# A change to a kernel

A Trainium2 kernel in raw Bass. Each change is traced through the code before it is run; then its result is given, and at the end why.

## The inputs

From the reference program:

~~~python
kernel_name = 'mk_prb_d1_jaxref_r4_dbcecd'
_drawn_inputs = setup_inputs
def setup_inputs(seed: int=0):
    np.random.seed(seed)
    _w = jnp.asarray
    def _L0_attn_setup():
        import jax, jax.numpy as jnp
        import numpy as np
        B, L, D_IN, D_OUT, H, WIN = (1, 512, 256, 256, 16, 64)
        D_H = D_OUT // H
        key = jax.random.key(seed)
        ks = jax.random.split(key, 5)
        s = 0.02
        return {'x': jax.random.normal(ks[0], (B, L, D_IN), dtype=jnp.float32), 'Wq': jax.random.normal(ks[1], (D_IN, D_OUT), dtype=jnp.float32) * s, 'Wk': jax.random.normal(ks[2], (D_IN, D_OUT), dtype=jnp.float32) * s, 'Wv': jax.random.normal(ks[3], (D_IN, D_OUT), dtype=jnp.float32) * s, 'Wo': jax.random.normal(ks[4], (D_OUT, D_IN), dtype=jnp.float32) * s}
    _L0_attn_in = _L0_attn_setup()
    def _L0_ffn_setup():
        import jax, jax.numpy as jnp
        import numpy as np
        EPS = 1e-06
        LN_EPS = 1e-05
        def _absmean_core(W):
            gamma = jnp.mean(jnp.abs(W)) + EPS
            Ws = W / gamma
            Wq = jnp.sign(Ws) * jnp.minimum(jnp.round(jnp.abs(Ws)), 1.0)
            return (Wq, gamma)
        @jax.custom_vjp
        def absmean(W):
            return _absmean_core(W)[0]
        def _absmean_fwd(W):
            Wq, gamma = _absmean_core(W)
            return (Wq, gamma)
        def _absmean_bwd(gamma, g):
            return (g / gamma,)
        absmean.defvjp(_absmean_fwd, _absmean_bwd)
        def layernorm(x, w, b, eps=LN_EPS):
            mu = jnp.mean(x, axis=-1, keepdims=True)
            var = jnp.mean((x - mu) ** 2, axis=-1, keepdims=True)
            return (x - mu) * jax.lax.rsqrt(var + eps) * w + b
        key = jax.random.key(seed)
        k1, k2, k3 = jax.random.split(key, 3)
        d, h = (256, 1024)
        B, T = (8, 512)
        return {'x': jax.random.normal(k1, (B, T, d), jnp.float32), 'W_fc': jax.random.normal(k2, (h, d), jnp.float32), 'ln_w': jnp.ones((h,), jnp.float32), 'ln_b': jnp.zeros((h,), jnp.float32), 'W_proj': jax.random.normal(k3, (d, h), jnp.float32)}
    _L0_ffn_in = _L0_ffn_setup()
    _d = {'L0_attn_x': _L0_attn_in['x'], 'L0_attn_Wq': _L0_attn_in['Wq'], 'L0_attn_Wk': _L0_attn_in['Wk'], 'L0_attn_Wv': _L0_attn_in['Wv'], 'L0_attn_Wo': _L0_attn_in['Wo'], 'L0_ffn_W_fc': _L0_ffn_in['W_fc'], 'L0_ffn_ln_w': _L0_ffn_in['ln_w'], 'L0_ffn_ln_b': _L0_ffn_in['ln_b'], 'L0_ffn_W_proj': _L0_ffn_in['W_proj']}
    _x0 = _d['L0_attn_x']
    _d['L0_attn_x'] = jax.random.normal(jax.random.fold_in(jax.random.key(seed), 1), (8, 512, 256), dtype=_x0.dtype)
    del _x0
    return _d
def setup_inputs(seed=0):
    import zlib
    import numpy as np
    out = dict(_drawn_inputs(seed))
    spreads = {'L0_ffn_ln_w': (1.0, 0.2), 'L0_ffn_ln_b': (0.0, 0.1)}
    factors = {'L0_attn_Wq': 8.0, 'L0_attn_Wk': 8.0, 'L0_attn_Wv': 8.0, 'L0_attn_Wo': 8.0}
    for name, (base, spread) in spreads.items():
        noise = np.random.default_rng([zlib.crc32(name.encode()), seed]).standard_normal(out[name].shape)
        drawn = base * np.exp(spread * noise) if base else spread * noise
        out[name] = jnp.asarray(drawn.astype(out[name].dtype))
    for name, factor in factors.items():
        out[name] = (out[name] * factor).astype(out[name].dtype)
    return out
~~~

## The kernel

This version passes the check below. Parts that the changes do not touch are left out, as marked.

~~~python
import concourse.bass as bass
from concourse import mybir
from contextlib import ExitStack
def attention_and_ternary_ffn(
    nc: bass.Bass,
    x: bass.AP,
    w_q: bass.AP,
    w_k: bass.AP,
    w_v: bass.AP,
    w_o: bass.AP,
    w_fc: bass.AP,
    ln_w: bass.AP,
# ... lines 13 to 15 left out
):
# ... lines 17 to 23 left out
    P = 128
    NB, L, D = x.shape
    HID = w_fc.shape[1]
    H = 16
    DH = D // H
    W = 64
    NT = L // P
    KD = D // P
    NH = HID // P
    NF = NH // 2
    NJ = L // W
    NP = H // 2
    HALF = NJ // 2
    VC = 2 * DH + 1
# ... lines 38 to 42 left out
    with ctx:
        def sb(name, shape, dt):
# ... lines 45 to 51 stand in the diff
        proj_t = sb("proj_t", [P, NH, D], fp16)
        lnw = sb("lnw", [P, NH], fp32)
        lnb = sb("lnb", [P, NH], fp32)
        lnw_s = sb("lnw_s", [P, NH], fp32)
# ... lines 56 to 63 left out
        attn_scale = sb("attn_scale", [P, 1], fp32)
        crow = sb("crow", [1, 2 * D], fp32)
        csum = sb("csum", [P, 2, D], fp32)
        ident = sb("ident", [P, P], fp32)
        ones = sb("ones", [P, P], fp32)
# ... lines 69 to 72 left out
        bn6 = sb("bn6", [P, NT, 6], fp32)
        mv = sb("mv", [P, NT, 2], fp32)
        veps = sb("veps", [P, NT], fp32)
        rstd = sb("rstd", [P, NT], fp32)
        xn = sb("xn", [P, NT, D], fp32)
        res = sb("res", [P, NT, D], fp32)
        xt_hi = sb("xt_hi", [P, KD, L], fp16)
        xt_lo = sb("xt_lo", [P, KD, L], fp16)
        qk_split = sb("qk_split", [P, 2, KD, 2, L], fp16)
# ... lines 82 to 85 left out
        gel = sb("gel", [P, NT, HID], fp32)
# ... lines 87 to 89 left out
        g_hi = sb("g_hi", [P, NH, L], fp16)
        g_lo = sb("g_lo", [P, NH, L], fp16)
        negmax = sb("negmax", [P, NJ, NP], fp32)
        mt = sb("mt", [4 * NP, 2, 2, P], bf16)
        shift = sb("shift", [P, NJ, NP * P], bf16)
        PB = 3
# ... lines 96 to 99 left out
        proj_t32 = flat[:, 0:2 * NH * D].bitcast(fp32).rearrange("p (k n) -> p k n", k=NH)
# ... lines 101 to 110 left out
        rs2 = sb("rs2", [P, NT], fp32)
        nrm2 = sb("nrm2", [P, NT], fp32)
        y_bufs = sb("y_bufs", [P, 3, NT, D], fp32)
        y_tmp, y_ffn, y_out = y_bufs[:, 0], y_bufs[:, 1], y_bufs[:, 2]
        proj_raw = y_bufs[:, 0:2].rearrange("p a t n -> p (a t) n")
        scratch = nc.dram_tensor("qk_scratch", [2, 2, D, L], fp16, kind="Internal").ap()
# ... lines 117 to 131 stand in the diff
        fc_done = event("fc_done", NF)
        sa_done = event("sa_done", NJ)
        mt_done = event("mt_done", 2)
        gt_done = event("gt_done", NF)
        proj_done = event("proj_done", NT)
        st_done = event("st_done", NJ)
        pv_done = event("pv_done", NJ)
        ct_done = event("ct_done", 2)
        wo_done = event("wo_done", NT)
        xt_hi_ready = event("xt_hi_ready", 1)
        qk_hi_ready = event("qk_hi_ready", 2)
        v_hi_ready = event("v_hi_ready", 1)
# ... lines 144 to 151 stand in the diff
        qk_ready = event("qk_ready", 2)
# ... lines 153 to 167 stand in the diff
        res_ready = event("res_ready", 1)
        rstd_ready = event("rstd_ready", 1)
        rstd2_ready = event("rstd2_ready", 1)
        p_lo_ready = event("p_lo_ready", NJ)
        w_loaded = sem("w_loaded")
        fc_loaded = sem("fc_loaded")
        ln_loaded = sem("ln_loaded")
        pool_const = sem("pool_const")
        consts_ready = sem("consts_ready")
# ... lines 177 to 185 stand in the diff
        scales_ready = sem("scales_ready")
        w_hi_ready = sem("w_hi_ready")
# ... lines 188 to 240 stand in the diff
                    sp.dma_start(scratch[s, part].rearrange("(k p) n -> p k n", p=P),
                                 qk_split[:, s, :, part]).then_inc(*sig(scratch_written[s]))
            def load_stack(b, s):
                wait(sp, b, scratch_written[s], 2)
                for half in range(2):
                    for a in range(2):
                        for c in range(2):
                            r = half * 4 * DH + (a * 2 + c) * DH
                            src = scratch[s, a if s == 0 else c].rearrange("(u d i) n -> u d i n", u=2, d=DH)[half]
                            if s == 0:
                                src = src.rearrange("d i (j q) -> d (i j) q", q=W)
                                dst = q_stack[r:r + DH].rearrange("p i j (u q) -> p (i j) u q", u=2)[:, :, half]
                            else:
                                dst = k_stack[r:r + DH, :, W:]
                            sp.dma_start(dst, src).then_inc(*sig(stacks_loaded))
            def shift_values(b):
                for part, ready in enumerate((v_hi_ready, v_ready)):
                    wait(sp, b, ready, 1)
                    sp.dma_start(v_odd[0:W, part, 1:NT], v_even[W:P, part, 0:NT - 1]).then_inc(*sig(v_shifted))
                    sp.dma_start(v_odd[W:P, part], v_even[0:W, part]).then_inc(*sig(v_shifted))
            def load_shift(b, h):
                wait(sp, b, mt_ready, h + 1)
                for c in range(2):
                    sp.dma_start(shift[W + c:W + c + 1, h * HALF:(h + 1) * HALF, :], mt[:, h, c, :]).then_inc(
                        *sig(shift_loaded[h]))
            def store(b, t):
                wait(sp, b, y_ready, t + 1)
                sp.dma_start(out[b, t * P:(t + 1) * P, :], y_out[:, t]).then_inc(*sig(stored))
            load_x(0)
            for i, w in enumerate((w_q, w_k, w_v, w_o)):
                sp.dma_start(w_raw[:, i], w.rearrange("(k p) n -> p k n", p=P)).then_inc(w_loaded, 16)
            sp.dma_start(lnw[:], ln_w).then_inc(ln_loaded, 16)
# ... lines 273 to 319 stand in the diff
            steps = [0]
            def step(ins):
# ... lines 322 to 324 left out
            def token_rstd(b):
                wait(pool, b, veps_ready, 1)
                g.tensor_tensor(rstd[:], veps[:], expo[:], ALU.pow).then_inc(*sig(rstd_ready))
            def hidden_rstd(b):
                wait(pool, b, var_ready, 1)
# ... lines 330 to 337 stand in the diff
                g.tensor_tensor(p_lo[:, j % PB], probs[:, j % PB], p_hi[:, j % PB], ALU.subtract).then_inc(
                    *sig(p_lo_ready))
# ... lines 340 to 345 left out
            g.affine_select(out=oh, in_=oh, compare_op=ALU.not_equal, fill=1.0, base=0,
                            pattern=[[0, 2], [1, W]], channel_multiplier=-1).then_inc(onehot_ready, 1)
# ... lines 348 to 360 left out
            for m in (mask_q[0:W].rearrange("p f u k -> p (f u) k"), mask_k[0:W]):
# ... lines 362 to 364 left out
                step(g.affine_select(out=m, in_=m, compare_op=ALU.is_ge, fill=NEG, base=W,
                                     pattern=[[0, n], [-1, P]], channel_multiplier=1))
            step(g.memset(mask_q[0:W, 1, :, 0:W], NEG))
            step(g.memset(mask_k[0:W, 1, 0:W], NEG))
            g.memset(mask_k[W:W + 2, :, :], 1.0).then_inc(consts_ready, 1)
# ... lines 370 to 407 stand in the diff
                s.activation(squares[:, t], gel[:, t], ACT.Square, accum_out=gsum[:, 1, t:t + 1]).then_inc(*sig(square_ready))
            def exp(b, j):
# ... lines 410 to 468 stand in the diff
            act.wait_ge(scales_ready, 1)
            for i in range(2):
                s.activation(w_hi[:, i], w_raw[:, i], ACT.Copy, scale=inv2[:, i:i + 1]).then_inc(w_hi_ready, 1)
            xt_upper(0)
            for i in range(2, 4):
                s.activation(w_hi[:, i], w_raw[:, i], ACT.Copy, scale=inv2[:, i:i + 1]).then_inc(w_hi_ready, 1)
            qk_upper(0, 0)
            qk_upper(0, 1)
# ... lines 477 to 488 stand in the diff
            pre = [0]
            def link_pre(ins):
                pre[0] += 1
                ins.then_inc(dve_pre, 1)
                dve.wait_ge(dve_pre, pre[0])
            def link(ins, b, name, n):
                ins.then_inc(*sig(name))
                wait(dve, b, name, n)
# ... lines 497 to 503 stand in the diff
                    last = v.bn_aggr(mv[:, t], bn6[:, t])
# ... lines 505 to 540 stand in the diff
                wait(dve, b, square_ready, NT)
                link(v.scalar_tensor_tensor(out=msq[:], in0=gsum[:, 0], scalar=-1.0 / (HID * HID), in1=gsum[:, 0],
                                            op0=ALU.mult, op1=ALU.mult), b, moment_step, 1)
                link(v.scalar_tensor_tensor(out=var2[:], in0=gsum[:, 1], scalar=1.0 / HID, in1=msq[:],
                                            op0=ALU.mult, op1=ALU.add), b, moment_step, 2)
                v.tensor_scalar(mean2[:], gsum[:, 0], -1.0 / HID, None, ALU.mult)
                v.tensor_scalar(var2[:], var2[:], 0.0, LN_EPS, ALU.max, ALU.add).then_inc(*sig(var_ready))
            def hidden_scales(b):
                wait(dve, b, rstd2_ready, 1)
                v.tensor_scalar(rs2[:], rstd2[:], pow2[:, 4:5], None, ALU.mult)
                link(v.tensor_tensor(nrm2[:], mean2[:], rstd2[:], ALU.mult), b, moment_step, 3)
            def add_projection(b, t):
# ... lines 553 to 566 stand in the diff
                    part = slice(a * W, (a + 1) * W)
                    last = v.tensor_tensor(ctxn[part, j], pv[part, :, a * DH:(a + 1) * DH],
                                           rden[part, j].unsqueeze(2).broadcast_to([W, NP, DH]), ALU.mult)
                last.then_inc(*sig(ctx_ready))
# ... lines 571 to 637 stand in the diff
                            apply_absolute_value=True)
            dve.wait_ge(ln_loaded, 32)
            v.tensor_reduce(red[:, 4:5], lnw[:], AX.X, ALU.max, apply_absolute_value=True).then_inc(red_ready, 1)
            normalize(0)
# ... lines 642 to 672 left out
            v.scalar_tensor_tensor(out=fc_t[:], in0=fc_raw, scalar=theta[:, 0:1], in1=bl,
                                   op0=ALU.is_gt, op1=ALU.subtract).then_inc(ternary_ready, 1)
            v_lower(0)
            dve.wait_ge(ternary_ready, 1)
            bl = below.rearrange("p (k n) -> p k n", k=NH)
            link_pre(v.tensor_scalar(bl, proj_raw, ntheta[:, 1:2], None, ALU.is_lt))
            v.scalar_tensor_tensor(out=proj_t32, in0=proj_raw, scalar=theta[:, 1:2], in1=bl,
# ... lines 680 to 694 stand in the diff
            PARTS = ((0, 0), (0, 1), (1, 0))
            xt = (xt_hi, xt_lo)
            wt = (w_hi, w_lo)
            gt = (g_hi, g_lo)
# ... lines 699 to 705 stand in the diff
                        for t in range(NT):
                            last = nc.tensor.transpose(ps[:, k, t * P:(t + 1) * P], xn[:, t, k * P:(k + 1) * P],
                                                       ident[:])
                    last.then_inc(*sig(xt_done))
# ... lines 710 to 715 stand in the diff
                            for pw, px in PARTS:
                                last = mm(ps[:, m], wt[pw][:, n, k, m * P:(m + 1) * P], xt[px][:, k],
                                          start=(i == 0), stop=(i == 3 * KD - 1))
# ... lines 719 to 724 stand in the diff
                            for px, pw in PARTS:
                                last = mm(ps[:, t // 2, (t % 2) * D:(t % 2 + 1) * D],
                                          xt[px][:, k, t * P:(t + 1) * P], wt[pw][:, 2, k],
                                          start=(i == 0), stop=(i == 3 * KD - 1))
# ... lines 729 to 734 stand in the diff
                            for px in range(2):
                                last = mm(ps[:, a], xt[px][:, k, n * P:(n + 1) * P], fc_t[:, k, a * L:(a + 1) * L],
                                          start=(i == 0), stop=(i == 2 * KD - 1))
                                i += 1
                    last.then_inc(*sig(fc_done))
# ... lines 740 to 755 left out
                elif kind == "st":
                    if n % HALF == 0:
                        wait(pe, b, shift_loaded[n // HALF], 2)
                    for a in range(2):
                        mm(ps[:, a], mask_k[:, 1 if n == 0 else 0], shift[:, n, a * 512:(a + 1) * 512],
                           start=True, stop=False)
                        for u in range(4):
                            i = a * 4 + u
                            last = mm(ps[:, a, u * P:(u + 1) * P], k_stack[:, i, n * W:n * W + P],
                                      q_stack[:, i, n], start=False, stop=(u == 3))
                    last.then_inc(*sig(st_done))
                elif kind == "gt":
                    wait(pe, b, gelu_ready, NT)
                    for a in range(2):
                        for t in range(NT):
                            last = nc.tensor.transpose(ps[:, a, t * P:(t + 1) * P],
                                                       gel[:, t, (2 * n + a) * P:(2 * n + a + 1) * P], ident[:])
                    last.then_inc(*sig(gt_done))
# ... lines 774 to 779 stand in the diff
                                      start=(i == 0 and pg == 0), stop=(i == NH - 1 and pg == 1))
                    last.then_inc(*sig(proj_done))
                elif kind == "pv":
# ... lines 783 to 786 left out
                    for i in range(NP):
                        for k, (pp, pw) in enumerate(PARTS):
                            last = mm(ps[:, i * VC:(i + 1) * VC], ps_hl[pp][:, n % PB, i], vals[:, pw, n // 2, i],
                                      start=(k == 0), stop=(k == 2))
                    last.then_inc(*sig(pv_done))
                elif kind == "ct":
                    wait(pe, b, ctx_ready, (n + 1) * HALF)
                    for i in range(HALF):
                        last = nc.tensor.transpose(ps[:, i * P:(i + 1) * P],
                                                   ctxn[:, n * HALF + i].rearrange("p u d -> p (u d)"), ident[:])
# ... lines 797 to 802 stand in the diff
                            last = mm(ps[:, 0:D], cts[pc][:, u, n * P:(n + 1) * P], wt[pw][:, 3, u],
# ... lines 804 to 838 stand in the diff
    import concourse.bacc as _bacc
# ... lines 840 to 865 left out
~~~

## The check

Each version is built for the chip and then run in the instruction-level simulator with its race detector on. The run must end, and the outputs must be finite and agree with the reference within bounds. A version can fail by a data race, a semaphore race, a deadlock, NaN or inf, wrong values, a read of memory that it has not written, or a refusal by the build. The simulator fills memory that was never written with NaN and refuses most reads of bytes that still belong to an earlier tile. The race detector takes semaphore waits and drains, with what follows from them, as order. Queue order serves between TensorE's matmuls and transposes, except in the row-tile case below; on another engine it does not order a compute instruction's write after an earlier compute instruction's read, whatever the distance. It also counts as data races, when nothing orders them, two engines on one PSUM bank and 32-partition quadrant, reads included; two matmuls from different row tiles of one tiling mode into one bank and quadrant; and two Pool instructions in which different Q7 cores both read or both write the same 16 partitions, the cores being counted from each operand's start partition. A wait on an engine's compute instruction covers its earlier compute instructions. Most reads of SBUF or PSUM bytes last written under another tensor's name are refused, padding included.

## Change 1, to the kernel above

~~~diff
--- before.py
+++ after.py
@@ -45,7 +45,7 @@
             return ctx.enter_context(nc.sbuf_tensor(name, shape, dt))
         def sem(name):
             return ctx.enter_context(nc.semaphore(name))
-        x_in = sb("x_in", [P, NT, D], fp32)
+        x_in = sb("x_in", [P, 2, NT, D], fp32)
         w_hi = sb("w_hi", [P, 4, KD, D], fp16)
         w_lo = sb("w_lo", [P, 4, KD, D], fp16)
         fc_t = sb("fc_t", [P, KD, HID], fp16)
@@ -117,15 +117,15 @@
         big = [ctx.enter_context(nc.psum_tensor(f"big{i}", [P, 2, 512], fp32)) for i in range(3)]
         small = [ctx.enter_context(nc.psum_tensor(f"small{i}", [P, 512], fp32)) for i in range(2)]
         PER = {}
-        def event(name, per, unit=1, ahead=0):
-            PER[name] = (sem(name), per * unit, unit, per * unit if ahead else 0)
+        def event(name, per, unit=1):
+            PER[name] = (sem(name), per, unit)
             return name
         x_loaded = event("x_loaded", 1, 16)
         scratch_written = [event(f"scratch_written{s}", 2, 16) for s in range(2)]
         stacks_loaded = event("stacks_loaded", 16, 16)
         v_shifted = event("v_shifted", 4, 16)
         shift_loaded = [event(f"shift_loaded{h}", 2, 16) for h in range(2)]
-        stored = event("stored", NT, 16, ahead=1)
+        stored = event("stored", NT, 16)
         xt_done = event("xt_done", 1)
         qk_done = event("qk_done", 2)
         v_done = event("v_done", 1)
@@ -144,8 +144,12 @@
         gelu_ready = event("gelu_ready", NF)
         square_ready = event("square_ready", NF)
         exp_ready = event("exp_ready", NJ)
-        p_hi_ready = event("p_hi_ready", NJ, ahead=1)
+        p_hi_ready = event("p_hi_ready", NJ)
         ct_hi_ready = event("ct_hi_ready", 2)
+        crow_done = event("crow_done", 1)
+        csum_done = event("csum_done", 1)
+        crow_copied = event("crow_copied", 1)
+        csum_copied = event("csum_copied", 1)
         xn_ready = event("xn_ready", 1)
         veps_ready = event("veps_ready", 1)
         xt_ready = event("xt_ready", 1)
@@ -153,15 +157,15 @@
         v_ready = event("v_ready", 1)
         g_hi_ready = event("g_hi_ready", NH)
         g_ready = event("g_ready", NH)
-        max_ready = event("max_ready", NJ, ahead=1)
-        mt_ready = event("mt_ready", 2, ahead=1)
+        max_ready = event("max_ready", NJ)
+        mt_ready = event("mt_ready", 2)
         var_ready = event("var_ready", 1)
-        proj_added = event("proj_added", NT, ahead=1)
+        proj_added = event("proj_added", NT)
         ffn_ready = event("ffn_ready", NT)
         rden_ready = event("rden_ready", NJ)
-        ctx_ready = event("ctx_ready", NJ, ahead=1)
-        ct_ready = event("ct_ready", 2, ahead=1)
-        y_ready = event("y_ready", NT, ahead=1)
+        ctx_ready = event("ctx_ready", NJ)
+        ct_ready = event("ct_ready", 2)
+        y_ready = event("y_ready", NT)
         ln_step = event("ln_step", 2)
         moment_step = event("moment_step", 3)
         max_step = event("max_step", 2)
@@ -177,9 +181,6 @@
         dve_pre = sem("dve_pre")
         red_ready = sem("red_ready")
         red_done = sem("red_done")
-        crow_done = sem("crow_done")
-        crow_ready = sem("crow_ready")
-        csum_done = sem("csum_done")
         onehot_ready = sem("onehot_ready")
         tiles_zeroed = sem("tiles_zeroed")
         shift_filled = sem("shift_filled")
@@ -188,53 +189,47 @@
         w_ready = sem("w_ready")
         ternary_ready = sem("ternary_ready")
         proj_t_ready = sem("proj_t_ready")
-        csum_ready = sem("csum_ready")
         def count(b, name, n):
-            _, per, unit, start = PER[name]
-            return b * per + (n * unit + start)
+            _, per, unit = PER[name]
+            return (b * per + n) * unit
         def wait(eng, b, name, n):
             eng.wait_ge(PER[name][0], count(b, name, n))
+        def wait_before(eng, b, name):
+            if b > 0:
+                eng.wait_ge(PER[name][0], count(b, name, 0))
         def sig(name):
             return PER[name][0], PER[name][2]
-        def start_ahead(eng, *names):
-            for name in names:
-                eng.sem_inc(PER[name][0], PER[name][3])
-        FRONT = [("xt", 0), ("qk", 0), ("qk", 1), ("v", 0), ("fc", 0), ("fc", 1), ("fc", 2), ("fc", 3), ("gt", 0), ("gt", 1)]
-        BOTH = [("sa", 0), ("sa", 1), ("sa", 2), ("gt", 2), ("sa", 3), ("gt", 3), ("sa", 4), ("mt", 0), ("sa", 5), ("sa", 6),
-                ("sa", 7), ("xt", 0), ("mt", 1), ("proj", 0), ("proj", 1), ("st", 0), ("st", 1), ("proj", 2), ("st", 2),
-                ("qk", 0), ("pv", 0), ("st", 3), ("qk", 1), ("pv", 1), ("st", 4), ("proj", 3), ("pv", 2), ("st", 5), ("pv", 3),
-                ("st", 6), ("pv", 4), ("st", 7), ("fc", 0), ("pv", 5), ("ct", 0), ("fc", 1), ("pv", 6), ("fc", 2), ("pv", 7),
-                ("wo", 0), ("wo", 1), ("fc", 3), ("ct", 1), ("v", 0), ("wo", 2), ("wo", 3), ("gt", 0), ("gt", 1)]
-        BACK = [j for j in BOTH if j not in FRONT]
+        FIRST = [("xt", 0), ("qk", 0), ("qk", 1), ("fc", 0), ("fc", 1), ("v", 0), ("fc", 2), ("fc", 3), ("gt", 0), ("gt", 1),
+                 ("gt", 2), ("gt", 3), ("crow", 0), ("csum", 0), ("proj", 0), ("proj", 1), ("proj", 2), ("proj", 3)]
+        PERIOD = [("xt", 0), ("fc", 0), ("fc", 1), ("sa", 0), ("sa", 1), ("fc", 2), ("sa", 2), ("sa", 3), ("fc", 3), ("sa", 4),
+                  ("mt", 0), ("sa", 5), ("qk", 0), ("sa", 6), ("sa", 7), ("qk", 1), ("mt", 1), ("st", 0), ("st", 1), ("gt", 0),
+                  ("pv", 0), ("st", 2), ("pv", 1), ("gt", 1), ("st", 3), ("pv", 2), ("st", 4), ("gt", 2), ("pv", 3), ("st", 5),
+                  ("pv", 4), ("gt", 3), ("st", 6), ("pv", 5), ("ct", 0), ("st", 7), ("pv", 6), ("wo", 0), ("wo", 1), ("pv", 7),
+                  ("v", 0), ("ct", 1), ("proj", 0), ("wo", 2), ("wo", 3), ("proj", 1), ("proj", 2), ("proj", 3)]
+        FRONT = [j for j in PERIOD if j in FIRST]
+        ORDER = [(0, kind, n) for kind, n in FIRST]
+        for b in range(NB):
+            ORDER += [(b + 1 if (kind, n) in FRONT else b, kind, n) for kind, n in PERIOD
+                      if (kind, n) not in FRONT or b + 1 < NB]
         READ_OUT = {"xt": xt_ready, "qk": qk_ready, "v": v_ready, "fc": gelu_ready, "sa": max_ready,
                     "mt": mt_ready, "gt": g_ready, "proj": proj_added, "st": p_hi_ready,
-                    "pv": ctx_ready, "ct": ct_ready, "wo": y_ready}
+                    "pv": ctx_ready, "ct": ct_ready, "wo": y_ready, "crow": crow_copied, "csum": csum_copied}
         IN_BIG = ("xt", "qk", "v", "fc", "sa", "st", "gt")
-        def emptied(kind, n):
-            return READ_OUT[kind], (2 * (n + 1) if kind == "gt" else n + 1)
-        slot = {}
+        slot, before = {}, {}
         for ring, is_big in ((big, True), (small, False)):
-            for i, j in enumerate([j for j in BOTH if (j[0] in IN_BIG) == is_big]):
+            jobs = [j for j in ORDER if (j[1] in IN_BIG) == is_big]
+            for i, j in enumerate(jobs):
                 slot[j] = ring[i % len(ring)]
-        def wait_slot(eng, b, order, i):
-            mine = slot[order[i]]
-            ahead = [j for j in order[:i] if slot[j] is mine]
-            if ahead:
-                kind, n = ahead[-1]
-                wait(eng, b + 1 if (kind, n) in FRONT and order is not FRONT else b, *emptied(kind, n))
-            elif order is not FRONT:
-                backs = [j for j in BOTH if slot[j] is mine and j not in FRONT]
-                fronts = [j for j in BOTH if slot[j] is mine and j in FRONT]
-                kind, n = backs[-1]
-                assert PER[READ_OUT[kind]][3] and kind != "gt"
-                wait(eng, b, READ_OUT[kind], n + 1 - PER[READ_OUT[kind]][1])
-                for kind, n in fronts:
-                    wait(eng, b, *emptied(kind, n))
+                before[j] = jobs[i - len(ring)] if i >= len(ring) else None
+        def wait_slot(eng, job):
+            if before[job]:
+                b, kind, n = before[job]
+                wait(eng, b, READ_OUT[kind], 2 * (n + 1) if kind == "gt" else n + 1)
         block = ctx.enter_context(nc.Block())
         @block.sync
         def _(sp):
             def load_x(b):
-                sp.dma_start(x_in[:], x[b].rearrange("(t p) d -> p t d", p=P)).then_inc(*sig(x_loaded))
+                sp.dma_start(x_in[:, b % 2], x[b].rearrange("(t p) d -> p t d", p=P)).then_inc(*sig(x_loaded))
             def write_scratch(b, s):
                 for part, ready in enumerate((qk_hi_ready, qk_ready)):
                     wait(sp, b, ready, s + 1)
@@ -273,47 +268,36 @@
             sp.dma_start(lnb[:], ln_b).then_inc(ln_loaded, 16)
             sp.dma_start(fc_raw, w_fc.rearrange("(k p) n -> p k n", p=P)).then_inc(fc_loaded, 16)
             sp.dma_start(proj_raw, w_proj.rearrange("(k p) n -> p k n", p=P)).then_inc(fc_loaded, 16)
-            start_ahead(sp, stored)
-            for s in range(2):
-                write_scratch(0, s)
+            load_x(1)
+            write_scratch(0, 0)
+            write_scratch(0, 1)
             sp.wait_ge(tiles_zeroed, 1)
-            for s in range(2):
-                load_stack(0, s)
+            load_stack(0, 0)
+            load_stack(0, 1)
             shift_values(0)
-            wait(sp, 0, res_ready, 1)
-            wait(sp, 0, xn_ready, 1)
-            load_x(1)
             sp.wait_ge(shift_filled, 1)
-            for b in range(NB - 1):
-                nxt = (b + 2) % NB
-                for v in [nxt * (L * D) * 4, b * (L * D) * 4, count(b, st_done, NJ)] + [
-                        count(b, mt_ready, h + 1) for h in range(2)] + [
-                        count(b, y_ready, t + 1) for t in range(NT)] + [
-                        count(b + 1, name, n) for name, n in (
-                            (qk_hi_ready, 1), (qk_hi_ready, 2), (qk_ready, 1), (qk_ready, 2), (res_ready, 1),
-                            (scratch_written[0], 2), (v_hi_ready, 1), (v_ready, 1), (xn_ready, 1))]:
-                    pass
+            for b in range(NB):
                 load_shift(b, 0)
+                if b + 1 < NB:
+                    write_scratch(b + 1, 0)
                 load_shift(b, 1)
-                write_scratch(b + 1, 0)
-                write_scratch(b + 1, 1)
-                wait(sp, b, st_done, NJ)
-                load_stack(b + 1, 0)
-                load_stack(b + 1, 1)
-                wait(sp, b + 1, xn_ready, 1)
-                wait(sp, b + 1, res_ready, 1)
-                load_x(nxt)
-                shift_values(b + 1)
+                if b + 1 < NB:
+                    write_scratch(b + 1, 1)
+                if b + 2 < NB:
+                    wait(sp, b, xn_ready, 1)
+                    wait(sp, b, res_ready, 1)
+                    load_x(b + 2)
+                if b + 1 < NB:
+                    wait(sp, b, st_done, NJ)
+                    load_stack(b + 1, 0)
+                    load_stack(b + 1, 1)
                 store(b, 0)
                 store(b, 1)
+                if b + 1 < NB:
+                    shift_values(b + 1)
                 store(b, 2)
                 store(b, 3)
-            last = NB - 1
-            load_shift(last, 0)
-            load_shift(last, 1)
-            for t in range(NT):
-                store(last, t)
-            wait(sp, last, stored, NT)
+            wait(sp, NB - 1, stored, NT)
         @block.gpsimd
         def _(pool):
             g = nc.gpsimd
@@ -330,8 +314,8 @@
                 g.tensor_tensor(rstd2[:], var2[:], expo[:], ALU.pow).then_inc(*sig(rstd2_ready))
             def residual(b):
                 wait(pool, b, x_loaded, 1)
-                wait(pool, b, proj_added, 0)
-                g.tensor_tensor(res[:], x_in[:], csum[:, 1:2, :].broadcast_to([P, NT, D]), ALU.add).then_inc(
+                wait_before(pool, b, proj_added)
+                g.tensor_tensor(res[:], x_in[:, b % 2], csum[:, 1:2, :].broadcast_to([P, NT, D]), ALU.add).then_inc(
                     *sig(res_ready))
             def lower_part(b, j):
                 wait(pool, b, p_hi_ready, j + 1)
@@ -370,38 +354,35 @@
             pool.wait_ge(consts_ready, 1)
             pool.wait_ge(red_ready, 2)
             g.partition_all_reduce(redall[:, 5:7], red[:, 5:7], P, bass.bass_isa.ReduceOp.add).then_inc(red_done, 1)
-            pool.wait_ge(csum_ready, 1)
+            hidden_rstd(0)
+            wait(pool, 0, csum_copied, 1)
             residual(0)
-            for b in range(NB - 1):
-                for v in [count(b, name, n) for name, n in ((var_ready, 1), *((p_hi_ready, j + 1) for j in range(NJ)))] + [
-                        count(b + 1, name, n) for name, n in ((veps_ready, 1), (x_loaded, 1), (proj_added, 0))]:
-                    pass
-                token_rstd(b + 1)
-                hidden_rstd(b)
+            token_rstd(1)
+            for b in range(NB):
+                if b + 1 < NB:
+                    residual(b + 1)
+                    hidden_rstd(b + 1)
                 for j in range(NJ):
                     lower_part(b, j)
-                residual(b + 1)
-            last = NB - 1
-            hidden_rstd(last)
-            for j in range(NJ):
-                lower_part(last, j)
+                    if j == 4 and b + 2 < NB:
+                        token_rstd(b + 2)
         @block.scalar
         def _(act):
             s = nc.scalar
             def xt_upper(b):
                 wait(act, b, xt_done, 1)
-                s.activation(xt_hi[:], slot["xt", 0][:], ACT.Copy).then_inc(*sig(xt_hi_ready))
+                s.activation(xt_hi[:], slot[b, "xt", 0][:], ACT.Copy).then_inc(*sig(xt_hi_ready))
             def qk_upper(b, i):
                 wait(act, b, qk_done, i + 1)
-                s.activation(qk_split[:, i, :, 0, :], slot["qk", i][:], ACT.Copy).then_inc(*sig(qk_hi_ready))
+                s.activation(qk_split[:, i, :, 0, :], slot[b, "qk", i][:], ACT.Copy).then_inc(*sig(qk_hi_ready))
             def v_upper(b):
                 wait(act, b, v_done, 1)
                 s.activation(v_even[:, 0, :, :, 0:2 * DH],
-                             slot["v", 0][:].rearrange("p k (t i d) -> p (k t) i d", i=NP, d=2 * DH),
+                             slot[b, "v", 0][:].rearrange("p k (t i d) -> p (k t) i d", i=NP, d=2 * DH),
                              ACT.Copy).then_inc(*sig(v_hi_ready))
             def gelu(b, t):
                 wait(act, b, fc_done, t + 1)
-                s.activation(gel[:, t], slot["fc", t][:].rearrange("p a n -> p (a n)"), ACT.Gelu,
+                s.activation(gel[:, t], slot[b, "fc", t][:].rearrange("p a n -> p (a n)"), ACT.Gelu,
                              accum_out=gsum[:, 0, t:t + 1]).then_inc(*sig(gelu_ready))
             def square(b, t):
                 wait(act, b, gelu_ready, t + 1)
@@ -410,59 +391,56 @@
                 wait(act, b, st_done, j + 1)
                 if j >= PB:
                     wait(act, b, pv_done, j - PB + 1)
-                st = slot["st", j][:].rearrange("p a (u n) -> p (a u) n", n=P)
+                st = slot[b, "st", j][:].rearrange("p a (u n) -> p (a u) n", n=P)
                 s.activation(probs[:, j % PB], st, ACT.Exp, scale=exp_scale[:, 0:1]).then_inc(*sig(exp_ready))
                 s.activation(p_hi[:, j % PB], st, ACT.Exp, scale=exp_scale[:, 0:1]).then_inc(*sig(p_hi_ready))
             def context_upper(b, h):
                 wait(act, b, ct_done, h + 1)
                 s.activation(ct_hi[:].rearrange("p u (j q) -> p j u q", q=W)[:, h * HALF:(h + 1) * HALF],
-                             slot["ct", h][:].rearrange("p (j u q) -> p j u q", u=2, q=W),
+                             slot[b, "ct", h][:].rearrange("p (j u q) -> p j u q", u=2, q=W),
                              ACT.Copy).then_inc(*sig(ct_hi_ready))
             def gelu_upper(b, c):
                 wait(act, b, gt_done, c + 1)
                 for a in range(2):
                     i = 2 * c + a
-                    s.activation(g_hi[:, i], slot["gt", c][:, a], ACT.Copy, scale=lnw_s[:, i:i + 1]).then_inc(
+                    s.activation(g_hi[:, i], slot[b, "gt", c][:, a], ACT.Copy, scale=lnw_s[:, i:i + 1]).then_inc(
                         *sig(g_hi_ready))
-            def both(b, front):
+            def period(b):
                 f = b + 1
-                square(b, 0)
-                square(b, 1)
-                square(b, 2)
-                gelu_upper(b, 2)
-                square(b, 3)
-                gelu_upper(b, 3)
+                front = f < NB
                 if front:
                     xt_upper(f)
+                    wait(act, b, var_ready, 1)
+                    gelu(f, 0)
+                    gelu(f, 1)
+                    square(f, 0)
+                    square(f, 1)
+                    gelu(f, 2)
+                    square(f, 2)
+                    gelu(f, 3)
+                    square(f, 3)
+                    qk_upper(f, 0)
+                    qk_upper(f, 1)
                 exp(b, 0)
                 exp(b, 1)
+                if front:
+                    gelu_upper(f, 0)
                 exp(b, 2)
                 if front:
-                    qk_upper(f, 0)
+                    gelu_upper(f, 1)
                 exp(b, 3)
-                if front:
-                    qk_upper(f, 1)
                 exp(b, 4)
+                if front:
+                    gelu_upper(f, 2)
                 exp(b, 5)
+                if front:
+                    gelu_upper(f, 3)
                 exp(b, 6)
+                context_upper(b, 0)
                 exp(b, 7)
                 if front:
-                    wait(act, b, gt_done, NF)
-                    wait(act, b, var_ready, 1)
-                    gelu(f, 0)
-                context_upper(b, 0)
-                if front:
-                    gelu(f, 1)
-                    gelu(f, 2)
-                    gelu(f, 3)
+                    v_upper(f)
                 context_upper(b, 1)
-                if front:
-                    wait(act, b, pv_done, NJ)
-                    v_upper(f)
-                    wait(act, b, proj_done, NT)
-                    gelu_upper(f, 0)
-                    gelu_upper(f, 1)
-            start_ahead(act, p_hi_ready)
             act.wait_ge(onehot_ready, 1)
             s.activation(shift[:].rearrange("p j (u q) -> p (j u) q", q=W),
                          onehot[:, 0:W].unsqueeze(1).broadcast_to([P, NJ * H, W]), ACT.Copy).then_inc(shift_filled, 1)
@@ -477,12 +455,11 @@
             v_upper(0)
             for t in range(NT):
                 gelu(0, t)
-            act.wait_ge(w_ready, 1)
-            gelu_upper(0, 0)
-            gelu_upper(0, 1)
-            for b in range(NB - 1):
-                both(b, True)
-            both(NB - 1, False)
+                square(0, t)
+            for c in range(NF):
+                gelu_upper(0, c)
+            for b in range(NB):
+                period(b)
         @block.vector
         def _(dve):
             v = nc.vector
@@ -497,7 +474,7 @@
             def statistics(b):
                 wait(dve, b, x_loaded, 1)
                 for t in range(NT):
-                    last = v.bn_stats(bn6[:, t], x_in[:, t])
+                    last = v.bn_stats(bn6[:, t], x_in[:, b % 2, t])
                 link(last, b, ln_step, 1)
                 v.memset(veps[:], 0.0)
                 for t in range(NT):
@@ -505,36 +482,38 @@
                 link(last, b, ln_step, 2)
                 v.tensor_scalar(veps[:], mv[:, :, 1], LN_EPS, None, ALU.add).then_inc(*sig(veps_ready))
             def normalize(b):
+                if b > 0:
+                    wait(dve, b - 1, xt_done, 1)
                 wait(dve, b, rstd_ready, 1)
                 for t in range(NT):
-                    last = v.tensor_scalar(xn[:, t], x_in[:, t], mv[:, t, 0:1], rstd[:, t:t + 1],
+                    last = v.tensor_scalar(xn[:, t], x_in[:, b % 2, t], mv[:, t, 0:1], rstd[:, t:t + 1],
                                            ALU.subtract, ALU.mult)
                 last.then_inc(*sig(xn_ready))
             def xt_lower(b):
                 wait(dve, b, xt_hi_ready, 1)
-                v.tensor_tensor(xt_lo[:], slot["xt", 0][:], xt_hi[:], ALU.subtract).then_inc(*sig(xt_ready))
+                v.tensor_tensor(xt_lo[:], slot[b, "xt", 0][:], xt_hi[:], ALU.subtract).then_inc(*sig(xt_ready))
             def qk_lower(b, i):
                 wait(dve, b, qk_hi_ready, i + 1)
-                v.tensor_tensor(qk_split[:, i, :, 1, :], slot["qk", i][:], qk_split[:, i, :, 0, :],
+                v.tensor_tensor(qk_split[:, i, :, 1, :], slot[b, "qk", i][:], qk_split[:, i, :, 0, :],
                                 ALU.subtract).then_inc(*sig(qk_ready))
             def v_lower(b):
                 wait(dve, b, v_hi_ready, 1)
                 v.tensor_tensor(v_even[:, 1, :, :, 0:2 * DH],
-                                slot["v", 0][:].rearrange("p k (t i d) -> p (k t) i d", i=NP, d=2 * DH),
+                                slot[b, "v", 0][:].rearrange("p k (t i d) -> p (k t) i d", i=NP, d=2 * DH),
                                 v_even[:, 0, :, :, 0:2 * DH], ALU.subtract).then_inc(*sig(v_ready))
             def gelu_lower(b, c):
                 for a in range(2):
                     i = 2 * c + a
                     wait(dve, b, g_hi_ready, i + 1)
-                    v.scalar_tensor_tensor(out=g_lo[:, i], in0=slot["gt", c][:, a], scalar=lnw_s[:, i:i + 1],
+                    v.scalar_tensor_tensor(out=g_lo[:, i], in0=slot[b, "gt", c][:, a], scalar=lnw_s[:, i:i + 1],
                                            in1=g_hi[:, i], op0=ALU.mult, op1=ALU.subtract).then_inc(*sig(g_ready))
             def maximum(b, j):
                 wait(dve, b, sa_done, j + 1)
-                v.tensor_reduce(negmax[:, j], slot["sa", j][:].rearrange("p a (u k) -> p (a u) k", k=P),
+                v.tensor_reduce(negmax[:, j], slot[b, "sa", j][:].rearrange("p a (u k) -> p (a u) k", k=P),
                                 AX.X, ALU.max, negate=True).then_inc(*sig(max_ready))
             def split_maxima(b, h):
                 wait(dve, b, mt_done, h + 1)
-                row = slot["mt", h][0:4 * NP, 0:P]
+                row = slot[b, "mt", h][0:4 * NP, 0:P]
                 link(v.tensor_copy(mt[:, h, 0], row), b, max_step, h + 1)
                 v.tensor_tensor(mt[:, h, 1], row, mt[:, h, 0], ALU.subtract).then_inc(*sig(mt_ready))
             def hidden_moments(b):
@@ -553,14 +532,14 @@
                 wait(dve, b, proj_done, t + 1)
                 if t == 0:
                     wait(dve, b, res_ready, 1)
-                v.scalar_tensor_tensor(out=y_tmp[:, t], in0=slot["proj", t][:, 0:D], scalar=rs2[:, t:t + 1],
+                v.scalar_tensor_tensor(out=y_tmp[:, t], in0=slot[b, "proj", t][:, 0:D], scalar=rs2[:, t:t + 1],
                                        in1=res[:, t], op0=ALU.mult, op1=ALU.add).then_inc(*sig(proj_added))
                 wait(dve, b, proj_added, t + 1)
                 v.scalar_tensor_tensor(out=y_ffn[:, t], in0=csum[:, 0], scalar=nrm2[:, t:t + 1],
                                        in1=y_tmp[:, t], op0=ALU.mult, op1=ALU.add).then_inc(*sig(ffn_ready))
             def scale_context(b, j):
                 wait(dve, b, pv_done, j + 1)
-                pv = slot["pv", j][:, 0:NP * VC].rearrange("p (u c) -> p u c", c=VC)
+                pv = slot[b, "pv", j][:, 0:NP * VC].rearrange("p (u c) -> p u c", c=VC)
                 v.reciprocal(rden[:, j], pv[:, :, 2 * DH]).then_inc(*sig(rden_ready))
                 wait(dve, b, rden_ready, j + 1)
                 for a in range(2):
@@ -571,67 +550,69 @@
             def context_lower(b, h):
                 wait(dve, b, ct_hi_ready, h + 1)
                 v.tensor_tensor(ct_lo[:].rearrange("p u (j q) -> p j u q", q=W)[:, h * HALF:(h + 1) * HALF],
-                                slot["ct", h][:].rearrange("p (j u q) -> p j u q", u=2, q=W),
+                                slot[b, "ct", h][:].rearrange("p (j u q) -> p j u q", u=2, q=W),
                                 ct_hi[:].rearrange("p u (j q) -> p j u q", q=W)[:, h * HALF:(h + 1) * HALF],
                                 ALU.subtract).then_inc(*sig(ct_ready))
             def add_attention(b, t):
                 wait(dve, b, wo_done, t + 1)
                 if t == 0:
-                    wait(dve, b, stored, 0)
-                    wait(dve, b, ffn_ready, NT)
-                v.scalar_tensor_tensor(out=y_out[:, t], in0=slot["wo", t][:, 0:D], scalar=attn_scale[:, 0:1],
+                    wait_before(dve, b, stored)
+                v.scalar_tensor_tensor(out=y_out[:, t], in0=slot[b, "wo", t][:, 0:D], scalar=attn_scale[:, 0:1],
                                        in1=y_ffn[:, t], op0=ALU.mult, op1=ALU.add).then_inc(*sig(y_ready))
-            def both(b, front):
+            def period(b):
                 f = b + 1
+                front = f < NB
+                if front:
+                    xt_lower(f)
                 maximum(b, 0)
                 maximum(b, 1)
                 maximum(b, 2)
-                if front:
-                    statistics(f)
                 maximum(b, 3)
-                gelu_lower(b, 2)
+                maximum(b, 4)
                 split_maxima(b, 0)
-                maximum(b, 4)
-                gelu_lower(b, 3)
-                if front:
-                    wait(dve, b, xt_done, 1)
-                    normalize(f)
                 maximum(b, 5)
-                hidden_moments(b)
+                if front:
+                    qk_lower(f, 0)
                 maximum(b, 6)
                 maximum(b, 7)
                 split_maxima(b, 1)
                 if front:
-                    xt_lower(f)
-                hidden_scales(b)
-                add_projection(b, 0)
-                add_projection(b, 1)
-                add_projection(b, 2)
-                if front:
-                    qk_lower(f, 0)
+                    qk_lower(f, 1)
+                    hidden_moments(f)
+                    gelu_lower(f, 0)
                 scale_context(b, 0)
-                if front:
-                    qk_lower(f, 1)
                 scale_context(b, 1)
-                add_projection(b, 3)
+                if front:
+                    gelu_lower(f, 1)
+                if f + 1 < NB:
+                    statistics(f + 1)
                 scale_context(b, 2)
+                if front:
+                    gelu_lower(f, 2)
                 scale_context(b, 3)
+                if f + 1 < NB:
+                    normalize(f + 1)
                 scale_context(b, 4)
+                if front:
+                    gelu_lower(f, 3)
+                    hidden_scales(f)
                 scale_context(b, 5)
                 context_lower(b, 0)
                 scale_context(b, 6)
-                scale_context(b, 7)
                 add_attention(b, 0)
                 add_attention(b, 1)
+                scale_context(b, 7)
+                if front:
+                    v_lower(f)
                 context_lower(b, 1)
                 if front:
-                    v_lower(f)
+                    add_projection(f, 0)
                 add_attention(b, 2)
                 add_attention(b, 3)
                 if front:
-                    gelu_lower(f, 0)
-                    gelu_lower(f, 1)
-            start_ahead(dve, max_ready, mt_ready, proj_added, ctx_ready, ct_ready, y_ready)
+                    add_projection(f, 1)
+                    add_projection(f, 2)
+                    add_projection(f, 3)
             statistics(0)
             dve.wait_ge(w_loaded, 64)
             v.tensor_reduce(red[:, 0:4], w_raw.rearrange("p a k n -> p a (k n)"), AX.X, ALU.max,
@@ -680,15 +661,22 @@
                                    op0=ALU.is_gt, op1=ALU.subtract).then_inc(proj_t_ready, 1)
             dve.wait_ge(proj_t_ready, 1)
             v.tensor_copy(proj_t[:], proj_t32).then_inc(ternary_ready, 1)
-            dve.wait_ge(crow_done, 1)
-            v.tensor_copy(crow[:], small[0][0:1, :]).then_inc(crow_ready, 1)
-            dve.wait_ge(csum_done, 1)
-            v.tensor_copy(csum[:].rearrange("p a n -> p (a n)"), small[1][:]).then_inc(csum_ready, 1)
             gelu_lower(0, 0)
             gelu_lower(0, 1)
-            for b in range(NB - 1):
-                both(b, True)
-            both(NB - 1, False)
+            gelu_lower(0, 2)
+            gelu_lower(0, 3)
+            wait(dve, 0, crow_done, 1)
+            v.tensor_copy(crow[:], slot[0, "crow", 0][0:1, :]).then_inc(*sig(crow_copied))
+            wait(dve, 0, csum_done, 1)
+            v.tensor_copy(csum[:].rearrange("p a n -> p (a n)"), slot[0, "csum", 0][:]).then_inc(*sig(csum_copied))
+            hidden_moments(0)
+            statistics(1)
+            normalize(1)
+            hidden_scales(0)
+            for t in range(NT):
+                add_projection(0, t)
+            for b in range(NB):
+                period(b)
         @block.tensor
         def _(pe):
             mm = nc.tensor.matmul
@@ -699,7 +687,8 @@
             cts = (ct_hi, ct_lo)
             ps_hl = (p_hi, p_lo)
             def job(b, kind, n):
-                ps = slot[kind, n]
+                ps = slot[b, kind, n]
+                wait_slot(pe, (b, kind, n))
                 if kind == "xt":
                     wait(pe, b, xn_ready, 1)
                     for k in range(KD):
@@ -710,6 +699,8 @@
                 elif kind == "qk":
                     if n == 0:
                         wait(pe, b, xt_ready, 1)
+                    if b == 0:
+                        pe.wait_ge(w_ready, n + 1)
                     for m in range(KD):
                         i = 0
                         for k in range(KD):
@@ -719,6 +710,8 @@
                                 i += 1
                     last.then_inc(*sig(qk_done))
                 elif kind == "v":
+                    if b == 0:
+                        pe.wait_ge(w_ready, 3)
                     for t in range(NT):
                         i = 0
                         for k in range(KD):
@@ -729,6 +722,10 @@
                                 i += 1
                     last.then_inc(*sig(v_done))
                 elif kind == "fc":
+                    if n == 0:
+                        wait(pe, b, xt_ready, 1)
+                    if b == 0:
+                        pe.wait_ge(ternary_ready, 1)
                     for a in range(2):
                         i = 0
                         for k in range(KD):
@@ -774,6 +771,8 @@
                 elif kind == "proj":
                     if n == 0:
                         wait(pe, b, g_ready, NH)
+                    if b == 0:
+                        pe.wait_ge(ternary_ready, 2)
                     for i in range(NH):
                         for pg in range(2):
                             last = mm(ps[:, 0:D], gt[pg][:, i, n * P:(n + 1) * P], proj_t[:, i],
@@ -797,6 +796,8 @@
                     last.then_inc(*sig(ct_done))
                 elif kind == "wo":
                     wait(pe, b, ct_ready, n // 2 + 1)
+                    if b == 0:
+                        pe.wait_ge(w_ready, 4)
                     i = 0
                     for u in range(2):
                         for pc, pw in PARTS:
@@ -804,35 +805,20 @@
                                       start=(i == 0), stop=(i == 5))
                             i += 1
                     last.then_inc(*sig(wo_done))
-            def run(b, order):
-                for i, (kind, n) in enumerate(order):
-                    wait_slot(pe, b, order, i)
-                    job(b + 1 if (kind, n) in FRONT and order is not FRONT else b, kind, n)
+                elif kind == "crow":
+                    pe.wait_ge(consts_ready, 1)
+                    pe.wait_ge(proj_t_ready, 1)
+                    for c, vec in enumerate((lnw, lnb)):
+                        for i in range(NH):
+                            last = mm(ps[0:1, c * D:(c + 1) * D], vec[:, i:i + 1], proj_t32[:, i],
+                                      start=(i == 0), stop=(i == NH - 1))
+                    last.then_inc(*sig(crow_done))
+                elif kind == "csum":
+                    wait(pe, b, crow_copied, 1)
+                    mm(ps[:], ones[0:1, :], crow[:], start=True, stop=True).then_inc(*sig(csum_done))
             pe.wait_ge(pool_const, 3)
-            for i, (kind, n) in enumerate(FRONT):
-                if kind == "qk":
-                    pe.wait_ge(w_ready, n + 1)
-                if kind == "v":
-                    pe.wait_ge(w_ready, 3)
-                if kind == "fc" and n == 0:
-                    pe.wait_ge(ternary_ready, 1)
-                wait_slot(pe, 0, FRONT, i)
-                job(0, kind, n)
-            pe.wait_ge(consts_ready, 1)
-            pe.wait_ge(proj_t_ready, 1)
-            for c, vec in enumerate((lnw, lnb)):
-                for i in range(NH):
-                    last = mm(small[0][0:1, c * D:(c + 1) * D], vec[:, i:i + 1], proj_t32[:, i],
-                              start=(i == 0), stop=(i == NH - 1))
-            last.then_inc(crow_done, 1)
-            pe.wait_ge(crow_ready, 1)
-            mm(small[1][:], ones[0:1, :], crow[:], start=True, stop=True).then_inc(csum_done, 1)
-            pe.wait_ge(csum_ready, 1)
-            pe.wait_ge(ternary_ready, 2)
-            pe.wait_ge(w_ready, 4)
-            for b in range(NB - 1):
-                run(b, BOTH)
-            run(NB - 1, BACK)
+            for b, kind, n in ORDER:
+                job(b, kind, n)
 _OUT_SHAPE = (8, 512, 256)
 def kernel(**inputs):
     import numpy as _np
~~~

### Trace

1. Hunks in order.
 - `x_in` grows from `[P, NT, D]` to `[P, 2, NT, D]` fp32, 4 KiB more per partition.
 - `event` loses `ahead`; `count` becomes `(b * per + n) * unit`; `wait_before` skips at b = 0.
 - `crow_done`, `csum_done`, `crow_copied`, `csum_copied` become events.
 - `FIRST`, `PERIOD`, `ORDER`: PSUM slots are now keyed by batch, and each job waits for the job one ring length earlier.
 - SP: `load_x(1)` moves before all scratch writes; `load_x(b + 2)` sits inside the loop.
 - Pool: `residual` and `hidden_rstd` run one batch ahead; `token_rstd` runs two ahead.
 - ACT and DVE: new prologues and `period`; `act.wait_ge(w_ready, 1)` and the wait on `ffn_ready` go.
 - PE: waits on constants move into `job`; `crow` and `csum` become jobs.

2. Counts. `x_loaded` has per 1, unit 16: batch 0 waits for 16, batch 1 for 32. `stored` before batch 1 waits for (1*4+0)*16 = 64. `proj_added` before batch 1 waits for 4. All match totals with no starting increment, and every `start_ahead` is gone with its offset.

3. Big ring in the prologue. xt, qk0, qk1 take big0, 1, 2. fc0 waits for `xt_ready` 1, fc1 for `qk_ready` 1, v for `qk_ready` 2, fc2 and fc3 for `gelu_ready` 1 and 2, gt0 for `v_ready` 1, gt1 and gt2 for `gelu_ready` 3 and 4, gt3 for `g_ready` 2. ACT runs `v_upper(0)` before the gelus, and DVE signals `ternary_ready` before `v_lower(0)`, so PE reaches v without a cycle. Part of the DVE prologue is left out, so where `qk_lower(0, ...)` sits cannot be quoted.

4. Small ring in the prologue. crow takes small0 and csum small1; proj0 waits for `crow_copied`, proj1 for `csum_copied`, proj2 and proj3 for `proj_added` 1 and 2. DVE copies crow, then csum, before its projections. Pool does `hidden_rstd(0)`, waits for csum, then `residual(0)` and `token_rstd(1)`; DVE gives var, then veps 2, then waits for rstd 2. It closes.

5. A middle period, as a deadlock question. The first big waits are xt on st6's `p_hi_ready` 7, fc0 on st7, fc1 on `v_ready`, sa0 on `xt_ready`, sa1 on gelu 0: all from earlier work, or from the heads of the ACT and DVE lists. qk0 waits for gelu 3, sa7 for sa5's maximum, gt0 for `qk_ready` 2. st3 waits for gt0's `g_ready`, which DVE gives before `scale_context(b, 0)`. `normalize(f + 1)` waits for Pool after `lower_part(b, 4)`, which needs exp 4 and st4; st4 is issued before pv3. pv7 waits for wo0's `y_ready`, and DVE has `add_attention(b, 0)` before `scale_context(b, 7)`. wo3 waits for `proj_added` 1, and DVE has `add_projection(f, 0)` before `add_attention(b, 2)`. No cycle appears; the last period only drops front jobs, and the slot chain is built from the real `ORDER`.

6. The removed `ffn_ready` wait: is y_ffn still ordered before `add_attention` reads it? In between, `split_maxima` waits for its own `max_step` signal on DVE, and a wait on an engine's compute instruction covers its earlier compute instructions. Overwrites: pv7 waits for wo0's `y_ready` and `scale_context(b, 7)` waits for pv7, so y_ffn[0] is free for `add_projection(f, 0)`; proj2 waits for wo3's `y_ready` 4, so slices 2 and 3 are free as well. Closed.

7. The removed `w_ready` wait on ACT: `gelu_upper` reads `lnw_s`. It waits for `gt_done`, and PE waited for `w_ready` 1 at qk0. What follows from a wait counts as order, so what the old wait gave is kept.

8. SBUF reuse. gsum and squares: ACT waits for `var_ready` of batch b before `gelu(f, 0)`. gel: ACT already waited for `gt_done` 4 of b. xt_hi: `xt_done(f)` is after v(b) on PE. xn: `wait(dve, b - 1, xt_done, 1)`. qk_split and scratch rest on sa waiting for the stack loads, whose lines are left out. v_even: v(f) follows pv7 on PE. The buffers behind `flat` are left out; the proj_t32 readers precede st on PE.

9. x_in reuse. `load_x(b + 2)` waits for `xn_ready` and `res_ready` of batch b, which cover statistics, normalize and residual of the same half. The bytes are safe from overwriting.

10. Does each wait on `x_loaded` name one DMA? SP issues `load_x(0)`, then the weight, ln, fc and proj loads, then `load_x(1)`. The printed prologue has no wait between these; the next wait is inside `write_scratch(0, 0)`. Both loads run `.then_inc(*sig(x_loaded))`, +16 each, on one semaphore. The replaced code had `wait(sp, 0, res_ready, 1)` and `wait(sp, 0, xn_ready, 1)` before `load_x(1)`, so load 0 had been consumed by then.

11. Could separate halves of x_in make it harmless? The bytes differ, but `statistics(0)` waits for `x_loaded >= 16`. That value can be load 0's sixteen increments, load 1's sixteen, or a mixture. The Trainium skill, page "DMA: Bandwidth & Descriptors", says that two DMAs in flight on one semaphore let a wait pass before the first has landed, and asks for one semaphore per in-flight slot. The same page says completion is not FIFO per issuing engine, so the loads between them do not order the two.

12. Could a later fact order them? `load_x(1)` would have to be issued after some wait reached from load 0's completion, and SP has made none. The wait for 32 at `statistics(1)` is a full total and sound; the wait for 16 in `statistics(0)` is not. Later pairs: `load_x(2)` follows `write_scratch(1, 1)`, which needs `qk_ready` of batch 1 and therefore load 1 consumed. So the fault is confined to the prologue.

13. Weighing. Slots, counts, WAR waits and the period's order close as far as printed. The one open fault is `x_loaded` fed by two unordered DMAs with a wait at 16. It is a property of the order, not of timing, so a detector finds it at the first statistics wait. The unordered read of x_in half 0 is its consequence and would be a data race if named that way. The forecast is a semaphore race.

Verdict before the run: it fails with a semaphore race (chance of passing: 7 in 100).

### Result

The version failed with a semaphore race.

~~~text
SemaphoreRace: SP (I-61) increments semaphore 100:x_loaded from 16 to 32 and is not ordered after DVE (I-1271)'s wait for it >= 16, which can be met by SP (I-52) (incremented it to 16) and also by this update: on hardware the wait may pass after either.
~~~

## Trying a fix

Steps 10 to 12 found this fault. SP (I-52) is `load_x(0)`, which raises `x_loaded` to 16; SP (I-61) is `load_x(1)`, raising it to 32; DVE (I-1271) is the wait in `statistics(0)`. A repair must order the second load after the first one's completion. Waiting on SP keeps the early load.

~~~diff
--- before.py
+++ after.py
@@ -269,4 +269,5 @@
             sp.dma_start(fc_raw, w_fc.rearrange("(k p) n -> p k n", p=P)).then_inc(fc_loaded, 16)
             sp.dma_start(proj_raw, w_proj.rearrange("(k p) n -> p k n", p=P)).then_inc(fc_loaded, 16)
+            wait(sp, 0, x_loaded, 1)
             load_x(1)
             write_scratch(0, 0)
~~~

The wait for 16 can only be met by load 0, so load 1's increments come after those that `statistics(0)` and `residual(0)` count. Load 0 needs nothing from SP later, so no cycle arises. Later loads follow `write_scratch(b + 1, 1)`, which rests on the preceding load. No count or space changes. The remaining risk is a fault that the early stop hid, perhaps at left-out buffers sharing memory; the printed reuse orders favour a pass. Chance of passing: 84 in 100.

The patched version passed the check.

The pass confirms that ordering load 1 behind load 0 on SP removes the race and that the wait adds no deadlock in the simulator; the patched version was not run on a chip. It cures the fault and keeps `load_x(1)` ahead of the scratch writes in SP's order, without a wait for batch 0's consumers. It gives up the overlap of the first two input loads. That order was not the only possible repair, as the try's "must" has it: with one semaphore for each half of `x_in`, the two loads could stay in flight together. The later loads passed unchanged.

## Why change 1 failed

The deciding rule is that, on a semaphore that only DMAs raise, such as `x_loaded`, an increment which a wait for at least a count leaves out must be ordered after that wait, or after the increments that it counts. Before the change, the waits for `res_ready` and `xn_ready` of batch 0 stood ahead of `load_x(1)`. A chip is exposed too: the Trainium skill's page on DMA bandwidth and descriptors reports such stale reads on trn2. Stale data in this kernel on a chip: not run.

The trace in hindsight. Step 12 overreaches in one word: `qk_ready` of batch 1 shows that load 1 has landed and that `statistics(1)` has passed its wait, but not that Pool's `residual(1)`, which also waits for 32, has consumed the data. Its conclusion still holds, because `load_x(2)` is ordered after the increments that the wait for 32 counts, and the bytes of half 1 are not its target. For the start, step 12 names only `statistics(0)`; `residual(0)` waits for 16 on the same semaphore, and the patch serves both. Steps 10 and 11 decided it and hold. The first message did not test step 12's claim that the fault is confined to the start; the pass, with the loads in the loop unchanged, bears it out. Steps 3 and 8 leaned on left-out lines. The patched version keeps the ring order, the batch order and the dropped `ffn_ready` and `w_ready` waits, so the doubts there are settled under the check, though not for the chip.

To carry over. When a load is double-buffered and its next DMA moves ahead of the first one's consumers, check that its increments on a shared semaphore are ordered after the first load's increments, or after every wait for the lower count; otherwise give each buffer its own semaphore.
